# A change to a kernel

A Trainium2 kernel in raw Bass. Each change is traced through the code before it is run; then its result is given, and at the end why.

## The inputs

From the reference program:

~~~python
kernel_name = 'mk_gnn_resnorm_d2_gnn_r8_4a3870'
~~~

The reference program's inputs, by name, type and shape:

~~~text
x: float32 [12500, 64]
src: int32 [200000]
dst: int32 [200000]
edge_attr_32: float32 [200000, 32]
edge_type_8: int32 [200000]
L0_gnn_u: float32 [16, 32]
L0_gnn_W1: float32 [192, 64]
L0_gnn_b1: float32 [64]
L0_gnn_W2: float32 [160, 64]
L0_gnn_b2: float32 [64]
L1_gnn_fc_weight: float32 [8, 64, 64]
L1_gnn_attn_weight: float32 [8, 128, 1]
~~~

## The kernel

This version passes the check below. Parts that the changes do not touch are left out, as marked.

~~~python
import concourse.bass as bass
from concourse import mybir
from contextlib import ExitStack
F32 = mybir.dt.float32
BF16 = mybir.dt.bfloat16
I32 = mybir.dt.int32
ALU = mybir.AluOpType
ACT = mybir.ActivationFunctionType
AXX = mybir.AxisListType.X
P = 128
N = 12500
D = 64
DE = 32
R = 8
E = 200000
NB = -(-N // P)
NP = NB * P
NT = -(-E // P)
O = 8
TO = -(-NT // O)
EP = TO * O * P
NTP = TO * O
SO = -(-(NT + NB - 1) // (4 * O)) * 4
# ... lines 24 to 34 stand in the diff
class Chain:
    def __init__(self, e, sem):
        self.e, self.sem = e, sem
# ... lines 38 to 45 stand in the diff
    v = t[0:shape[0], 0:n]
    return v.rearrange("p (a b) -> p a b", b=shape[2]) if len(shape) == 3 else v
def phase_inputs(nc, A):
    with ExitStack() as ctx:
        sem = lambda n: ctx.enter_context(nc.semaphore(n))
        sb = lambda n, s, d: ctx.enter_context(nc.sbuf_tensor(n, s, d))
# ... lines 52 to 64 left out
        s_chk, s_w, s_z, s_id, s_v, s_pe, s_pc, s_b0 = (sem(n) for n in (
# ... lines 66 to 68 left out
        def _(e):
# ... lines 70 to 73 left out
            e.dma_start(awb[:, :, :], A.aw_in.rearrange("r c z -> (r c z)").partition_broadcast(D)
                        .rearrange("p (r c) -> p r c", r=R)).then_inc(s_w, 16)
# ... lines 76 to 89 left out
        def _(e):
# ... lines 91 to 95 left out
            e.memset(A.ident[:, :], 0.0).then_inc(s_z, 1)
            e.wait_ge(s_z, 1)
            e.affine_select(out=A.ident[:, :], in_=A.ident[:, :], compare_op=ALU.not_equal, fill=1.0,
                            base=0, pattern=[[-1, P]], channel_multiplier=1)
# ... lines 100 to 106 left out
        def _(e):
            done = Chain(e, s_v)
            e.wait_ge(s_chk, 32)
            done(e.tensor_tensor(out=gt[:, :], in0=cur[:, :], in1=nxt[:, :], op=ALU.is_gt))
            done(e.tensor_reduce(out=cnt[:, :], in_=gt[:, :], axis=AXX, op=ALU.add))
# ... lines 112 to 125 stand in the diff
            e.wait_ge(s_b0, 16)
            done(e.tensor_tensor(out=A.rhs0[D:D + 1, 0:2 * D], in0=pu[D:D + 1, :], in1=bb[D:D + 1, :], op=ALU.add))
            done(e.memset(A.rhs0[D:D + 1, D:2 * D], 0.0))
            done(e.tensor_tensor(out=A.b2row[0:1, :], in0=pu0[0:1, D:2 * D], in1=A.b2row[0:1, :], op=ALU.add))
        @block.tensor
        def _(e):
# ... lines 132 to 139 left out
    return e.snap(r, min_val=0, max_val=EP)
def phase_order(nc, A):
    with ExitStack() as ctx:
        sem = lambda n: ctx.enter_context(nc.semaphore(n))
        sb = lambda n, s, d: ctx.enter_context(nc.sbuf_tensor(n, s, d))
# ... lines 145 to 157 left out
        s_cp, s_ld, s_v, s_lo, s_oh, s_cnt, s_ea, s_ef, s_pos = (sem("or_" + n) for n in (
            "copied loaded dve lower oh cnt ea ea_free pos").split())
        s_sc = [sem(f"or_scattered{k}") for k in range(4)]
# ... lines 161 to 163 left out
        def _(e):
# ... lines 165 to 179 left out
        def _(e):
            bad = descends(e, A, "or_pool")
            with e.If(bad > 0):
                e.memset(lower[:, :], 1.0).then_inc(s_lo, 1)
                e.wait_ge(s_lo, 1)
                e.affine_select(out=lower[:, :], in_=lower[:, :], compare_op=ALU.is_gt, fill=0.0,
                                base=0, pattern=[[1, P]], channel_multiplier=-1).then_inc(s_lo, 1)
                with e.Fori(0, NTP) as t:
                    take(e, s_pos)
                    for k, (col, to) in enumerate(((cols[0], A.dst_s), (cols[1], A.src_s), (cols[2], A.typ_s), (ea, A.ea_s))):
                        src = ea[:, :] if k == 3 else A.or_col[:, k:k + 1]
# ... lines 191 to 193 left out
        def _(e):
# ... lines 195 to 225 left out
        def _(e):
# ... lines 227 to 233 left out
def phase_slots(nc, A):
# ... lines 235 to 237 left out
    with ExitStack() as ctx:
        sem = lambda n: ctx.enter_context(nc.semaphore(n))
        sb = lambda n, s, d: ctx.enter_context(nc.sbuf_tensor(n, s, d))
# ... lines 241 to 246 left out
        on = sb("ones_row", [1, NT], F32)
# ... lines 248 to 259 left out
        tg = sb("typ_rows", [P, SC, P], I32)
        df = sb("dst_f", [P, SC, P], F32)
        tf = sb("typ_f", [P, SC, P], F32)
# ... lines 263 to 269 stand in the diff
        ps = [ctx.enter_context(nc.psum_tensor(f"ps_slots{i}", [P, 512], F32)) for i in range(8)]
        s_ld, s_g, s_v, s_p, s_pe, s_dm, s_rw, s_rb, s_done = (sem(n) for n in (
            "sl_load", "sl_gather", "sl_dve", "sl_pool", "sl_pe", "sl_out", "sl_row", "sl_rowback", "sl_dve_to_pe"))
        s_idx = sem("sl_idx")
        s_row2 = sem("sl_row2")
        s_tab = sem("sl_tab")
# ... lines 276 to 280 left out
        def _(e):
# ... lines 282 to 291 left out
            e.dma_start(A.brow[0:1, :], A.rows_d[0:1, :]).then_inc(s_row2, 16)
            e.dma_start(A.trow[0:1, :], A.rows_d[1:2, :]).then_inc(s_row2, 16)
            e.wait_ge(s_tab, 1)
            e.dma_start(A.typ_d, typ[:, :]).then_inc(s_dm, 16)
# ... lines 296 to 301 left out
        def _(e):
            e.wait_ge(s_idx, 1)
            for c in range(SC):
                for to, of in ((dg, d2), (tg, t2)):
                    e.indirect_dma_start(out=to[:, c, :], out_offset=None, in_=of[:, :],
                                         in_offset=bass.IndirectOffsetOnAxis(ap=tki[:, c:c + 1], axis=0)).then_inc(s_g, 16)
        @block.vector
        def _(e):
# ... lines 310 to 387 left out
        def _(e):
# ... lines 389 to 404 left out
            base = n[0]
            k = 2
            first = 3
            def bank():
                nonlocal k
                k += 1
                if k - first >= 2:
                    e.wait_ge(s_done, base + k - first - 1)
                return ps[k % 2]
# ... lines 414 to 425 left out
            base = base + (k - first + 1) + 1
# ... lines 427 to 433 left out
def split3(e, done, out3, src, rem, w, n):
    cut = lambda i: out3[:, 0:n, i * w:(i + 1) * w]
    done(e.tensor_copy(cut(0), src))
    done(e.tensor_tensor(out=rem, in0=src, in1=cut(0), op=ALU.subtract))
    done(e.tensor_copy(cut(1), rem))
    done(e.tensor_tensor(out=rem, in0=rem, in1=cut(1), op=ALU.subtract))
    done(e.tensor_copy(cut(2), rem))
def phase_nodes0(nc, A):
    G4 = [(b, min(4, NB - b)) for b in range(0, NB, 4)]
    with ExitStack() as ctx:
        sem = lambda n: ctx.enter_context(nc.semaphore(n))
        sb = lambda n, s, d: ctx.enter_context(nc.sbuf_tensor(n, s, d))
# ... lines 446 to 457 left out
        def _(e):
# ... lines 459 to 474 left out
        def _(e):
            for g, (b0, n) in enumerate(G4):
# ... lines 477 to 481 left out
                e.copy(A32[:, b0:b0 + n, :], pa[g % 2][:, 0:n, :]).then_inc(s_a, 1)
        @block.vector
        def _(e):
# ... lines 485 to 491 left out
            e.wait_ge(s_a, len(G4))
# ... lines 493 to 495 left out
        def _(e):
            for g, (b0, n) in enumerate(G4):
                e.wait_ge(s_b, g + 1)
                e.dma_start(Bv[:, b0:b0 + n, :], Bst[:, g % 2, 0:n, :]).then_inc(s_bdma[g % 2], 16)
            for i in range(2):
                e.wait_ge(s_bdma[i], 16 * len(range(i, len(G4), 2)))
def drive(e, emit, last_lag):
    static = lambda s: emit(s, s % Q, s // Q, lambda lag: 0 <= s - lag < SO, lambda ahead: s + ahead < TO)
    first = -(-last_lag // Q)
    last = TO // Q - 1
    for s in range(first * Q):
        static(s)
    on = lambda x: True
    with e.Fori(first, last) as turn:
        for q in range(Q):
            emit(turn * Q + q, q, turn, on, on)
    for s in range(last * Q, SO + last_lag):
        static(s)
def weave(*streams):
    streams = list(streams)
    while streams:
        for g in list(streams):
            if next(g, streams) is streams:
                streams.remove(g)
def load_regs(e, regs, row, s):
    e.reg_load(regs, row[0:1, bass.ds(s * O, O)])
def phase_layer0(nc, A):
    with ExitStack() as ctx:
        sem = lambda n: ctx.enter_context(nc.semaphore(n))
# ... lines 525 to 546 stand in the diff
        s_ix = sem("l0_ix")
        block = ctx.enter_context(nc.Block())
# ... lines 549 to 551 left out
        def _(e):
            e.dma_start(idx[:, :], A.ix0_d).then_inc(s_ix, 16)
            e.sem_inc(S["ea_free"], Q)
            bad = descends(e, A, "l0_sp")
            def emit(s, q, turn, on, tile):
                if tile(0):
                    take(e, S["ea_free"])
                    with e.If(bad == 0):
                        e.dma_start(ea[:, q, :, :], eav[:, bass.ds(s * O, O), :]).then_inc(s_ea[q], 16)
                    with e.Else():
                        e.dma_start(ea[:, q, :, :], eas[:, bass.ds(s * O, O), :]).then_inc(s_ea[q], 16)
            drive(e, emit, 0)
        @block.gpsimd
        def _(e):
            def emit(s, q, turn, on, tile):
                if tile(0):
                    take(e, S["ir_full"])
                    for j in range(O):
                        e.indirect_dma_start(out=G[:, q, j, :], out_offset=None, in_=A.Btab[:, :],
                                             in_offset=bass.IndirectOffsetOnAxis(ap=ir[:, q, j:j + 1], axis=0)).then_inc(s_g[q], 16)
            drive(e, emit, 0)
        @block.scalar
        def _(e):
# ... lines 575 to 595 stand in the diff
            drive(e, emit, 3)
# ... lines 597 to 605 stand in the diff
                    take(e, S["eat_full"])
                    e.sem_inc(S["ea_free"], 1)
                if tile(0):
# ... lines 609 to 684 stand in the diff
    done(e.tensor_scalar(out=mean, in0=mean, scalar1=1.0 / D, scalar2=None, op0=ALU.mult))
    done(e.tensor_tensor(out=y, in0=y, in1=mean.unsqueeze(2).to_broadcast([P, n, D]), op=ALU.subtract))
    done(e.tensor_tensor(out=x2, in0=y, in1=y, op=ALU.mult))
    done(e.tensor_reduce(out=var, in_=x2, axis=AXX, op=ALU.add))
    act_sqrt()
    done(e.reciprocal(out=var, in_=var))
    done(e.tensor_tensor(out=x2, in0=y, in1=var.unsqueeze(2).to_broadcast([P, n, D]), op=ALU.mult))
def phase_mid(nc, A):
    G4 = [(b, min(4, NB - b)) for b in range(0, NB, 4)]
    LNB = 14
    assert NB % LNB == 0
    with ExitStack() as ctx:
        sem = lambda n: ctx.enter_context(nc.semaphore(n))
        sb = lambda n, s, d: ctx.enter_context(nc.sbuf_tensor(n, s, d))
# ... lines 699 to 706 stand in the diff
        pm = [bank(ctx, nc, f"q_h{i}", [P, 4, D]) for i in range(2)]
# ... lines 708 to 717 stand in the diff
                if g >= 2:
                    e.wait_ge(s_xt, g - 1)
                for j in range(n):
                    last = e.transpose(pt[g % 2][:, j, :], A.XA[:, b0 + j, 0:2 * D], A.ident[:, :])
# ... lines 722 to 730 left out
            for g, (b0, n) in enumerate(G4):
                e.wait_ge(s_x1, -(-(b0 + n) // LNB))
# ... lines 733 to 738 left out
                for j in range(n):
                    b = b0 + j
                    if b >= 2:
# ... lines 742 to 748 stand in the diff
            for g, (b0, n) in enumerate(G4):
                e.wait_ge(s_pt, g + 1)
                if g >= 2:
                    e.wait_ge(s_h, g - 1)
                e.copy(xaT[:, g % 2, 0:n, :], pt[g % 2][:, 0:n, :]).then_inc(s_xt, 1)
# ... lines 754 to 761 left out
            for g, (b0, n) in enumerate(G4):
                e.wait_ge(s_pt1, g + 1)
                if g >= 2:
                    e.wait_ge(s_z0, 4 * (g - 1))
                e.copy(x1T[0:D, g % 2, 0:n, :], pt[g % 2][0:D, 0:n, :]).then_inc(s_x1t, 1)
# ... lines 767 to 779 stand in the diff
                e.scalar_tensor_tensor(out=Y[:, b0:b0 + n, :], in0=pm[g % 2][:, 0:n, :], scalar=0.0,
                                       in1=A.XA[:, b0:b0 + n, 0:D], op0=ALU.max, op1=ALU.add).then_inc(s_y, 1)
            e.wait_ge(s_y, len(G4))
            for i in range(NB // LNB):
                def root():
                    e.sem_inc(s_sq, 1)
                    e.wait_ge(s_sd, i + 1)
# ... lines 787 to 825 stand in the diff
        mr = sb("mrun", [P, Q * O + 1], F32)
        m3 = sb("m3", [P, 2, O, 3], BF16)
        rem = sb("mrem", [P, O], F32)
        fd = sb("fd", [P, Q, O], F32)
        ff = sb("ff", [P, Q, O], F32)
# ... lines 831 to 845 stand in the diff
        block = ctx.enter_context(nc.Block())
        @block.sync
        def _(e):
            e.dma_start(idx[:, :], A.ix1_d).then_inc(s_ix, 16)
            e.dma_start(typ[:, :], A.typ_d).then_inc(s_ix, 16)
# ... lines 851 to 853 left out
        def _(e):
            def emit(s, q, turn, on, tile):
                if tile(0):
                    take(e, S["ir_full"])
                    for j in range(O):
                        e.indirect_dma_start(out=G[:, q, j, :], out_offset=None, in_=A.Ztab[:, :],
                                             in_offset=bass.IndirectOffsetOnAxis(ap=ir[:, q, j:j + 1], axis=0)).then_inc(s_g[q], 16)
            drive(e, emit, 0)
        @block.scalar
        def _(e):
            done = Chain(e, S["act"])
            e.wait_ge(s_ix, 48)
            for q in range(Q):
                e.copy(ir[:, q, :], idx[:, q * O:(q + 1) * O]).then_inc(S["ir_full"], 1)
            e.sem_inc(S["ring_free"], LEAD)
            def emit(s, q, turn, on, tile):
                if on(4):
                    r, o = (q - 4) % Q, q % 2
                    take(e, S["fd_full"])
                    e.activation(ff[:, r, :], fd[:, r, :], ACT.Exp).then_inc(S["ff_full"], 1)
                    take(e, S["ed_full"])
                    done(e.activation(ex[:, o, :], ed[:, o, :], ACT.Exp))
                    take(e, S["ohx_free"])
                    for j in range(O):
                        ins = e.activation(OHx[:, o, j, :], OH[:, r, j, :], ACT.Copy, scale=ex[:, o, j:j + 1])
                    done(ins)
# ... lines 880 to 892 stand in the diff
            drive(e, emit, 4)
        @block.tensor
        def _(e):
            breg = [e.alloc_register(f"l1pb{j}") for j in range(O)]
            treg = [e.alloc_register(f"l1pt{j}") for j in range(O)]
            e.sem_inc(S["oh_free"], Q)
            e.sem_inc(S["ohx_free"], 2)
            e.sem_inc(S["ohe_free"], 2)
            def emit(s, q, turn, on, tile):
                if on(3):
                    take(e, S["ohe_full"])
                    for h in range(2):
                        take(e, S[f"x_free{h}"])
                        for j in range(4):
# ... lines 907 to 919 stand in the diff
                    if tile(-2):
                        take(e, S["ring_full"])
                    take(e, S["e_used"])
                    for j in range(O):
# ... lines 924 to 939 stand in the diff
                    take(e, S["s_free"])
                    for j in range(O):
# ... lines 942 to 947 stand in the diff
            for h in range(2):
                e.sem_inc(S[f"x_free{h}"], 1)
            drive(e, emit, 4)
        @block.vector
        def _(e):
            done = Chain(e, S["dve"])
            breg = [e.alloc_register(f"l1vb{j}") for j in range(O)]
            e.wait_ge(s_ix, 48)
            done(e.memset(mr[:, :], 0.0))
            done(e.memset(A.acc1[:, :, :], 0.0))
            def emit(s, q, turn, on, tile):
# ... lines 959 to 965 stand in the diff
                if on(5):
                    load_regs(e, breg, A.brow, s - 5)
                    take(e, S["ff_full"])
                    take(e, S["s_full"])
                    e.sem_inc(S["ohx_free"], 1)
                    e.sem_inc(S["ring_free"], 1)
                    for j in range(O):
                        b = e.snap(breg[j], min_val=0, max_val=NB)
                        acc = A.acc1[:, bass.ds(b, 1), :]
# ... lines 975 to 993 stand in the diff
                    part = lambda i: m3[:, (q - 3) % 2, :, i:i + 1]
                    if r == 0:
                        e.tensor_copy(mr[:, 0:1], mr[:, Q * O:Q * O + 1])
                    for h in range(2):
                        take(e, S[f"x_full{h}"])
                        e.tensor_reduce(out=ms[:, 4 * h:4 * h + 4], in_=pX[h][:, :, :], axis=AXX, op=ALU.max).then_inc(S["dve"], 1)
# ... lines 1000 to 1002 left out
                    e.tensor_tensor_scan(out=run, data0=cont[:, bass.ds((s - 3) * O, O)], data1=ms[:, :], initial=mr[:, r * O:r * O + 1],
                                         op0=ALU.mult, op1=ALU.max).then_inc(S["dve"], 1)
                    yield
                    after()
                    e.tensor_copy(part(0), run.unsqueeze(2)).then_inc(S["dve"], 1)
                    e.tensor_tensor(out=fd[:, r, :], in0=last, in1=cont[:, bass.ds((s - 3) * O, O)], op=ALU.mult).then_inc(S["fdm"], 1)
                    yield
                    after()
                    e.tensor_tensor(out=rem[:, :].unsqueeze(2), in0=run.unsqueeze(2), in1=part(0), op=ALU.subtract).then_inc(S["dve"], 1)
                    take(e, S["fdm"])
                    e.tensor_tensor(out=fd[:, r, :], in0=fd[:, r, :], in1=run, op=ALU.subtract).then_inc(S["fd_full"], 1)
                    yield
                    after()
                    e.tensor_copy(part(1), rem[:, :].unsqueeze(2)).then_inc(S["dve"], 1)
                    yield
                    after()
                    e.tensor_tensor(out=part(2), in0=rem[:, :].unsqueeze(2), in1=part(1), op=ALU.subtract).then_inc(S["m3_full"], 1)
                    yield
                if on(2):
# ... lines 1022 to 1024 left out
                    e.tensor_tensor(out=pr[:, :, :].rearrange("p s (a r) -> p s a r", r=R),
                                    in0=pE[:, :, :].rearrange("p s (a r) -> p s a r", r=R),
                                    in1=TY[:, :, :].unsqueeze(2).to_broadcast([P, O, 3, R]), op=ALU.mult).then_inc(S["dve"], 1)
# ... lines 1028 to 1030 left out
                    e.tensor_reduce(out=ev[:, r, :], in_=pr[:, :, :], axis=AXX, op=ALU.add).then_inc(S["dve"], 1)
                    yield
                    after()
                    take(e, S["ohe_free"])
# ... lines 1035 to 1050 stand in the diff
    with ExitStack() as ctx:
        sem = lambda n: ctx.enter_context(nc.semaphore(n))
        sb = lambda n, s, d: ctx.enter_context(nc.sbuf_tensor(n, s, d))
# ... lines 1054 to 1057 left out
        s_v, s_sq, s_sd, s_o, s_od = (sem("out_" + n) for n in ("dve", "sq", "sd", "ready", "dma"))
# ... lines 1059 to 1061 left out
        def _(e):
# ... lines 1063 to 1075 left out
        def _(e):
# ... lines 1077 to 1080 left out
        def _(e):
# ... lines 1082 to 1089 left out
    pass
def build(nc, A):
    with ExitStack() as ctx:
# ... lines 1093 to 1103 stand in the diff
        A.or_col = sb("or_col", [P, 3], I32)
# ... lines 1105 to 1111 stand in the diff
        A.acc1 = A.XA[:, :, D:2 * D + 1]
        phase_inputs(nc, A)
        phase_order(nc, A)
        phase_slots(nc, A)
        with ExitStack() as c1:
            A.A3 = sb("A3", [P, NB + 1, 3 * D], BF16, c1)
# ... lines 1118 to 1122 left out
def kernel(**inputs):
# ... lines 1124 to 1127 left out
    A = Arrays()
# ... lines 1129 to 1151 left out
    dr = lambda n, s, d: nc.dram_tensor(n, s, d, kind="Internal").ap()
    A.dst_s = dr("dst_s", (NTP, P), I32)
    A.src_s = dr("src_s", (NTP, P), I32)
    A.typ_s = dr("typ_s", (NTP, P), I32)
    A.ea_s = dr("ea_s", (EP, DE), F32)
# ... lines 1157 to 1163 stand in the diff
    A.out = nc.dram_tensor("out_x", (N, D), F32, kind="ExternalOutput").ap()
    build(nc, A)
    return run(nc, [feed], core_ids=[0]).results[0]["out_x"]
~~~

## The check

Each version is built for the chip and then run in the instruction-level simulator with its race detector on. The run must end, and the outputs must be finite and agree with the reference within bounds. A version can fail by a data race, a semaphore race, a deadlock, NaN or inf, wrong values, a read of memory that it has not written, or a refusal by the build. The simulator fills memory that was never written with NaN and refuses most reads of bytes that still belong to an earlier tile.

## Change 1, to the kernel above

~~~diff
--- before.py
+++ after.py
@@ -24,11 +24,12 @@
 NS = SO * O
 SC = NS // P
 RING = 160
-ZW = D + 2
+ZW = D + 3
 DST_PAD = 16000
 EPS = 1e-5
 Q = 4
 LEAD = RING // O - (2 * O - 2 + NB - 1) // O
+assert LEAD > 5
 assert NS >= NT + NB - 1 and NS % P == 0 and TO % Q == 0 and SO % Q == 0
 def take(e, sem, n=1):
     e.wait_ge(sem, n).then_inc(sem, -n)
@@ -38,8 +39,8 @@
     def __call__(self, ins):
         ins.then_inc(self.sem, 1)
         take(self.e, self.sem)
-def bank(ctx, nc, name, shape):
-    t = ctx.enter_context(nc.psum_tensor(name, [P, 512], F32))
+def bank(ctx, nc, name, shape, dtype=F32):
+    t = ctx.enter_context(nc.psum_tensor(name, [P, 512 if dtype is F32 else 1024], dtype))
     n = 1
     for w in shape[1:]:
         n *= w
@@ -112,14 +113,16 @@
             e.wait_ge(s_id, 1)
             e.sem_inc(s_pe, 1)
             done(e.memset(A.rhs1[:, :], 0.0))
-            z8 = A.rhs1[:, 0:R * ZW].rearrange("i (r c) -> i r c", c=ZW)
+            done(e.tensor_copy(A.iota_h[:, :], A.iota[:, :]))
+            done(e.tensor_copy(A.ident_h[:, :], A.ident[:, :]))
+            z8 = A.rhs1[:, 0:R * (D + 1)].rearrange("i (r c) -> i r c", c=D + 1)
             done(e.memset(z8[D:D + 1, :, D:D + 1], 1.0))
             e.wait_ge(s_w, 16 * 14)
             done(e.tensor_copy(z8[0:D, :, 0:D], fct[:, :, :]))
             for half in range(2):
                 done(e.tensor_tensor(out=prod[:, :, :], in0=fct[:, :, :],
                                      in1=awb[:, :, half * D:(half + 1) * D], op=ALU.mult))
-                out = z8[0:D, :, D + 1:D + 2] if half == 0 else A.rhs1[0:D, R * ZW:R * ZW + R]
+                out = A.rhs1[0:D, R * (D + 1 + half):R * (D + 2 + half)]
                 done(e.tensor_reduce(out=out, in_=prod[:, :, :], axis=AXX, op=ALU.add))
             e.wait_ge(s_pc, 1)
             done(e.tensor_copy(A.flag[0:1, 0:1], pcnt[0:1, 0:1]))
@@ -263,7 +266,7 @@
         junk = df[:, :, :].rearrange("p c k -> p (c k)")[:, 0:NT]
         snat = sb("src_nat", [P, SC, P], I32)
         tnat = sb("typ_nat", [P, SC, P], I32)
-        typ = sb("typ_slot", [P, NS], F32)
+        typ = sb("typ_slot", [P, NS], BF16)
         ix0 = sb("idx_src", [P, NTP], I32)
         ix1 = sb("idx_z", [P, NTP], I32)
         contb = sb("cont_b", [P, NS], F32)
@@ -525,22 +528,23 @@
         sb = lambda n, s, d: ctx.enter_context(nc.sbuf_tensor(n, s, d))
         pb = lambda n, s: bank(ctx, nc, n, s)
         ring = sb("ring0", [P, RING, D], F32)
-        OH = sb("oh0", [P, Q, O, P], F32)
-        OHT = sb("oht0", [P, Q, O, P], BF16)
+        OH = sb("oh0", [P, Q, O, P], BF16)
+        OHT = sb("oht0", [P, 2, O, P], BF16)
         G = sb("g0", [P, Q, O, D], F32)
         idx = sb("idx0", [P, NTP], I32)
         ir = sb("ir0", [P, Q, O], I32)
-        msg = sb("msg", [P, 2, O, D], F32)
+        pre = sb("pre", [P, 2, O, D], F32)
+        rem = sb("msg_rem", [P, 2, O, D], F32)
+        msg3 = sb("msg3", [P, 2, 3, O, D], BF16)
         ea = sb("ea", [P, Q, O, DE], F32)
         eaT = sb("eaT", [P, 2, 2, P], F32)
-        pT = [pb(f"p0_t{h}", [P, 4, P]) for h in range(2)]
+        pT = [bank(ctx, nc, f"p0_t{h}", [P, O, P], BF16) for h in range(2)]
         pE = pb("p0_ea", [P, 2, P])
         pC = pb("p0_c", [P, O, D])
-        pM = pb("p0_m", [P, O, D])
-        pS = pb("p0_s", [P, O, D])
-        names = ("oh_full oh_free t_full0 t_full1 oht_full oht_free ea_full ea_free eap_full eap_free "
-                 "eat_full c_full c_free base_full ring_free m_full msg_full msg_free s_full s_free "
-                 "g_free ir_full dve").split()
+        pM = [pb(f"p0_m{h}", [P, O, D]) for h in range(2)]
+        pS = [pb(f"p0_s{h}", [P, O, D]) for h in range(2)]
+        names = ("oh_full t_full oht_full eap_full eat_full ea_free c_full c_free base_full ring_free m_full m_free "
+                 "pre_full hi_full rem_full mid_full msg_full s_full s_free g_free ir_full base acc pre").split()
         S = {n: sem("l0_" + n) for n in names}
         s_g = [sem(f"l0_g{q}") for q in range(Q)]
         s_ea = [sem(f"l0_ea{q}") for q in range(Q)]
@@ -575,21 +579,20 @@
             e.wait_ge(s_ix, 16)
             for q in range(Q):
                 e.copy(ir[:, q, :], idx[:, q * O:(q + 1) * O]).then_inc(S["ir_full"], 1)
-            e.sem_inc(S["oht_free"], Q)
-            e.sem_inc(S["msg_free"], 2)
             def emit(s, q, turn, on, tile):
+                o = (q - 3) % 2
+                if on(1):
+                    take(e, S["t_full"])
+                    e.copy(OHT[:, (q - 1) % 2, :, :], pT[(q - 1) % 2][:, :, :]).then_inc(S["oht_full"], 1)
                 if on(3):
-                    take(e, S["m_full"])
-                    take(e, S["msg_free"])
-                    e.activation(msg[:, (q - 3) % 2, :, :], pM[:, :, :], ACT.Relu).then_inc(S["msg_full"], 1)
+                    take(e, S["pre_full"])
+                    e.activation(msg3[:, o, 0, :, :], pre[:, o, :, :], ACT.Relu).then_inc(S["hi_full"], 1)
                 if tile(0):
                     take(e, S["eap_full"])
                     e.copy(eaT[:, q % 2, :, :], pE[:, :, :]).then_inc(S["eat_full"], 1)
-                if on(1):
-                    take(e, S["oht_free"])
-                    for h in range(2):
-                        take(e, S[f"t_full{h}"])
-                        e.copy(OHT[:, (q - 1) % Q, 4 * h:4 * h + 4, :], pT[h][:, :, :]).then_inc(S["oht_full"], 1)
+                if on(3):
+                    take(e, S["rem_full"])
+                    e.copy(msg3[:, o, 1, :, :], rem[:, o, :, :]).then_inc(S["mid_full"], 1)
                 if on(1) and tile(Q - 1):
                     take(e, S["g_free"])
                     e.copy(ir[:, (q - 1) % Q, :], idx[:, bass.ds((s + Q - 1) * O, O)]).then_inc(S["ir_full"], 1)
@@ -597,9 +600,15 @@
         @block.tensor
         def _(e):
             breg = [e.alloc_register(f"l0pb{j}") for j in range(O)]
-            treg = [e.alloc_register(f"l0pt{j}") for j in range(O)]
-            e.sem_inc(S["oh_free"], Q)
             def emit(s, q, turn, on, tile):
+                if on(4):
+                    take(e, S["msg_full"])
+                    take(e, S["s_free"])
+                    for j in range(O):
+                        for part in range(3):
+                            last = e.matmul(pS[q % 2][:, j, :], OH[:, (q - 4) % Q, j, :], msg3[:, q % 2, part, j, :],
+                                            start=(part == 0), stop=(part == 2))
+                    last.then_inc(S["s_full"], 1)
                 if tile(0):
                     e.wait_ge(s_ea[q], 16 * turn + 16)
                 if on(1) and tile(-1):
@@ -609,76 +618,96 @@
                     for h in range(2):
                         last = e.transpose(pE[:, h, :], ea[:, q, 4 * h:4 * h + 4, :].rearrange("p t f -> p (t f)"), A.ident[:, :])
                     last.then_inc(S["eap_full"], 1)
-                if on(2):
-                    take(e, S["oht_full"], 2)
                 if on(1):
                     take(e, S["oh_full"])
-                    for h in range(2):
-                        for j in range(4):
-                            last = e.transpose(pT[h][:, j, :], OH[:, (q - 1) % Q, 4 * h + j, :], A.ident[:, :])
-                        last.then_inc(S[f"t_full{h}"], 1)
+                    for j in range(O):
+                        last = e.transpose(pT[(q - 1) % 2][:, j, :], OH[:, (q - 1) % Q, j, :], A.ident_h[:, :])
+                    last.then_inc(S["t_full"], 1)
                 if on(1) and tile(-1):
                     take(e, S["c_free"])
                     for h in range(2):
                         last = e.matmul(pC[:, 4 * h:4 * h + 4, :], eaT[:, (q - 1) % 2, h, :], A.W1c4[:, :], start=True, stop=True)
                     last.then_inc(S["c_full"], 1)
-                if on(3):
-                    take(e, S["msg_full"])
                 if on(2):
                     load_regs(e, breg, A.brow, s - 2)
-                    load_regs(e, treg, A.trow, s - 2)
-                    if tile(-2):
-                        take(e, S["base_full"])
+                    take(e, S["oht_full"])
+                    take(e, S["m_free"])
                     for j in range(O):
                         b = e.snap(breg[j], min_val=0, max_val=NB)
-                        t = e.snap(treg[j], min_val=0, max_val=RING - 1)
                         for part in range(3):
-                            e.matmul(pM[:, j, :], OHT[:, (q - 2) % Q, j, :], A.A3[:, bass.ds(b, 1), part * D:(part + 1) * D],
-                                     start=(part == 0), stop=False)
-                        last = e.matmul(pM[:, j, :], A.ident[:, :], ring[:, bass.ds(t, 1), :], start=False, stop=True)
+                            last = e.matmul(pM[q % 2][:, j, :], OHT[:, q % 2, j, :], A.A3[:, bass.ds(b, 1), part * D:(part + 1) * D],
+                                            start=(part == 0), stop=(part == 2))
                     last.then_inc(S["m_full"], 1)
-                if on(3):
-                    e.sem_inc(S["oht_free"], 1)
-                    e.sem_inc(S["ring_free"], 1)
-                    take(e, S["s_free"])
-                    for j in range(O):
-                        last = e.matmul(pS[:, j, :], OH[:, (q - 3) % Q, j, :], msg[:, (q - 3) % 2, j, :], start=True, stop=True)
-                    last.then_inc(S["s_full"], 1)
-            drive(e, emit, 3)
+            drive(e, emit, 4)
         @block.vector
         def _(e):
-            done = Chain(e, S["dve"])
             breg = [e.alloc_register(f"l0vb{j}") for j in range(O)]
+            treg = [e.alloc_register(f"l0vt{j}") for j in range(O)]
             e.sem_inc(S["c_free"], 1)
-            e.sem_inc(S["s_free"], 1)
+            e.sem_inc(S["s_free"], 2)
+            e.sem_inc(S["m_free"], 2)
             e.sem_inc(S["ring_free"], LEAD)
-            def emit(s, q, turn, on, tile):
-                if on(4):
-                    load_regs(e, breg, A.brow, s - 4)
-                    take(e, S["s_full"])
-                    e.sem_inc(S["oh_free"], 1)
-                    e.sem_inc(S["msg_free"], 1)
+            def sums(s, q, on):
+                if on(5):
+                    load_regs(e, breg, A.brow, s - 5)
                     for j in range(O):
                         b = e.snap(breg[j], min_val=0, max_val=NB)
                         acc = A.XA[:, bass.ds(b, 1), D:2 * D]
-                        done(e.tensor_tensor(out=acc, in0=acc, in1=pS[:, j:j + 1, :], op=ALU.add))
+                        if j:
+                            take(e, S["acc"])
+                        e.tensor_tensor(out=acc, in0=acc, in1=pS[(q - 5) % 2][:, j:j + 1, :], op=ALU.add).then_inc(S["acc"], 1)
+                        yield
+                    take(e, S["acc"])
                     e.sem_inc(S["s_free"], 1)
+                if on(4):
+                    take(e, S["s_full"])
                 if on(0):
-                    take(e, S["oh_free"])
-                    e.tensor_tensor(out=OH[:, q, :, :], in0=A.iota[:, :].unsqueeze(1).to_broadcast([P, O, P]),
+                    e.tensor_tensor(out=OH[:, q, :, :], in0=A.iota_h[:, :].unsqueeze(1).to_broadcast([P, O, P]),
                                     in1=A.dstl[:, bass.ds(s * O, O)].unsqueeze(2).to_broadcast([P, O, P]),
                                     op=ALU.is_equal).then_inc(S["oh_full"], 1)
+                    yield
+            def messages(s, q, turn, on, tile):
+                o = (q - 3) % 2
+                if on(3):
+                    load_regs(e, treg, A.trow, s - 3)
+                    take(e, S["m_full"])
+                    if tile(-3):
+                        take(e, S["base_full"])
+                    for j in range(O):
+                        t = e.snap(treg[j], min_val=0, max_val=RING - 1)
+                        last = e.tensor_tensor(out=pre[:, o, j:j + 1, :], in0=pM[(q - 3) % 2][:, j:j + 1, :], in1=ring[:, bass.ds(t, 1), :], op=ALU.add)
+                        if j == O - 1:
+                            last.then_inc(S["pre"], 1)
+                        yield
+                    take(e, S["pre"])
+                    e.sem_inc(S["pre_full"], 1)
+                    e.sem_inc(S["m_free"], 1)
+                    e.sem_inc(S["ring_free"], 1)
                 if on(1) and tile(-1):
                     r = (q - 1) % Q
                     n = turn if q else turn - 1
                     e.wait_ge(s_g[r], 16 * O * n + 16 * O)
                     take(e, S["c_full"])
                     take(e, S["ring_free"])
-                    done(e.tensor_tensor(out=ring[:, bass.ds(((s - 1) * O) % RING, O), :], in0=G[:, r, :, :], in1=pC[:, :, :], op=ALU.add))
+                    e.tensor_tensor(out=ring[:, bass.ds(((s - 1) * O) % RING, O), :], in0=G[:, r, :, :], in1=pC[:, :, :], op=ALU.add).then_inc(S["base"], 1)
+                    yield
+                if on(3):
+                    take(e, S["hi_full"])
+                    e.scalar_tensor_tensor(out=rem[:, o, :, :], in0=pre[:, o, :, :], scalar=0.0, in1=msg3[:, o, 0, :, :],
+                                           op0=ALU.max, op1=ALU.subtract).then_inc(S["rem_full"], 1)
+                    yield
+                if on(1) and tile(-1):
+                    take(e, S["base"])
                     e.sem_inc(S["base_full"], 1)
                     e.sem_inc(S["c_free"], 1)
                     e.sem_inc(S["g_free"], 1)
-            drive(e, emit, 4)
+                if on(3):
+                    take(e, S["mid_full"])
+                    e.tensor_tensor(out=msg3[:, o, 2, :, :], in0=rem[:, o, :, :], in1=msg3[:, o, 1, :, :], op=ALU.subtract).then_inc(S["msg_full"], 1)
+                    yield
+            def emit(s, q, turn, on, tile):
+                weave(messages(s, q, turn, on, tile), sums(s, q, on))
+            drive(e, emit, 5)
 def layernorm(e, act_sqrt, done, y, x2, st, n):
     mean, var = st
     done(e.tensor_reduce(out=mean, in_=y, axis=AXX, op=ALU.add))
@@ -699,8 +728,8 @@
         Y = sb("Y", [P, NB, D], F32)
         xaT = sb("xaT", [P, 2, 4, P], F32)
         x1T = sb("x1T", [D + 1, 2, 4, P], F32)
-        Zst = sb("Z_stage", [P, 4, R * ZW], F32)
-        S2 = sb("S2", [P, NB, R], F32)
+        Zst = sb("Z_stage", [P, 2, 4, R, ZW], F32)
+        S12 = sb("S12", [P, NB, 2 * R], F32)
         mean = sb("mean", [P, LNB], F32)
         var = sb("var", [P, LNB], F32)
         pt = [bank(ctx, nc, f"q_t{i}", [P, 4, P]) for i in range(2)]
@@ -708,10 +737,12 @@
         pz = [bank(ctx, nc, f"q_z{i}", [P, 512]) for i in range(4)]
         s_pt, s_xt, s_h, s_y, s_v, s_on, s_sq, s_sd, s_x1, s_pt1, s_x1t, s_z0, s_zv, s_za = (sem("mid_" + n) for n in (
             "pt xt h y dve ones sqrt_in sqrt_out x1 pt1 x1t z zv za").split())
-        s_zd = [sem(f"mid_zd{i}") for i in range(4)]
+        s_zd = [sem(f"mid_zd{i}") for i in range(2)]
+        s_zg = sem("mid_zg")
         block = ctx.enter_context(nc.Block())
         Zv = A.Ztab.rearrange("(b p r) c -> p b (r c)", p=P, r=R)
-        HALF = R * ZW // 2
+        HALF = R * (D + 1) // 2
+        rel = lambda ap: ap.rearrange("p (r c) -> p r c", c=D + 1)
         @block.tensor
         def _(e):
             for g, (b0, n) in enumerate(G4):
@@ -742,7 +773,7 @@
                         e.wait_ge(s_zv, b - 1)
                         e.wait_ge(s_za, b - 1)
                     e.matmul(pz[2 * (b % 2)][:, 0:HALF], x1T[:, g % 2, j, :], A.rhs1[:, 0:HALF], start=True, stop=True)
-                    e.matmul(pz[2 * (b % 2) + 1][:, 0:HALF + R], x1T[:, g % 2, j, :], A.rhs1[:, HALF:2 * HALF + R],
+                    e.matmul(pz[2 * (b % 2) + 1][:, 0:HALF + 2 * R], x1T[:, g % 2, j, :], A.rhs1[:, HALF:2 * HALF + 2 * R],
                              start=True, stop=True).then_inc(s_z0, 1)
         @block.scalar
         def _(e):
@@ -767,13 +798,14 @@
                 for j in range(n):
                     b = b0 + j
                     e.wait_ge(s_z0, b + 1)
-                    if b >= 4:
-                        e.wait_ge(s_zd[b % 4], 16 * (b // 4))
-                    e.copy(S2[:, b, :], pz[2 * (b % 2) + 1][:, HALF:HALF + R])
-                    e.copy(Zst[:, b % 4, HALF:2 * HALF], pz[2 * (b % 2) + 1][:, 0:HALF]).then_inc(s_za, 1)
+                    if g >= 2:
+                        e.wait_ge(s_zd[g % 2], 16 * (g // 2))
+                    e.copy(S12[:, b, :], pz[2 * (b % 2) + 1][:, HALF:HALF + 2 * R])
+                    e.copy(Zst[:, g % 2, j, R // 2:R, 0:D + 1], rel(pz[2 * (b % 2) + 1][:, 0:HALF])).then_inc(s_za, 1)
         @block.vector
         def _(e):
             done = Chain(e, s_v)
+            done(e.memset(Zst[:, :, :, :, D + 1:D + 3], 0.0))
             e.memset(x1T[D:D + 1, :, :, :], 1.0).then_inc(s_on, 1)
             for g, (b0, n) in enumerate(G4):
                 e.wait_ge(s_h, g + 1)
@@ -787,39 +819,50 @@
                 sl = slice(i * LNB, (i + 1) * LNB)
                 layernorm(e, root, done, Y[:, sl, :], A.x1[:, sl, :], (mean[:, :], var[:, :]), LNB)
                 e.sem_inc(s_x1, 1)
-            for b in range(NB):
-                e.wait_ge(s_z0, b + 1)
-                if b >= 4:
-                    e.wait_ge(s_zd[b % 4], 16 * (b // 4))
-                done(e.tensor_copy(Zst[:, b % 4, 0:HALF], pz[2 * (b % 2)][:, 0:HALF]))
-                e.sem_inc(s_zv, 1)
+            for g, (b0, n) in enumerate(G4):
+                for j in range(n):
+                    b = b0 + j
+                    e.wait_ge(s_z0, b + 1)
+                    if g >= 2:
+                        e.wait_ge(s_zd[g % 2], 16 * (g // 2))
+                    e.tensor_copy(Zst[:, g % 2, j, 0:R // 2, 0:D + 1], rel(pz[2 * (b % 2)][:, 0:HALF])).then_inc(s_zv, 1)
+                e.wait_ge(s_za, b0 + n)
+                parts = Zst[:, g % 2, 0:n, :, D + 1:D + 3].bitcast(BF16)
+                src = S12[:, b0:b0 + n, 0:R].unsqueeze(3)
+                done(e.tensor_copy(parts[:, :, :, 0:1], src))
+                done(e.tensor_tensor(out=src, in0=src, in1=parts[:, :, :, 0:1], op=ALU.subtract))
+                done(e.tensor_copy(parts[:, :, :, 1:2], src))
+                done(e.tensor_tensor(out=parts[:, :, :, 2:3], in0=src, in1=parts[:, :, :, 1:2], op=ALU.subtract))
+                e.sem_inc(s_zg, 1)
+            e.wait_ge(s_zv, NB)
             done(e.memset(A.S23[:, NB:NB + 1, :], 0.0))
-            e.wait_ge(s_za, NB)
-            split3(e, done, A.S23, S2[:, :, :], S2[:, :, :], R, NB)
+            split3(e, done, A.S23, S12[:, :, R:2 * R], S12[:, :, R:2 * R], R, NB)
         @block.sync
         def _(e):
-            for b in range(NB):
-                e.wait_ge(s_zv, b + 1)
-                e.wait_ge(s_za, b + 1)
-                e.dma_start(Zv[:, b, :], Zst[:, b % 4, :]).then_inc(s_zd[b % 4], 16)
-            for i in range(4):
-                e.wait_ge(s_zd[i], 16 * len(range(i, NB, 4)))
+            for g, (b0, n) in enumerate(G4):
+                e.wait_ge(s_zg, g + 1)
+                e.wait_ge(s_zv, b0 + n)
+                e.wait_ge(s_za, b0 + n)
+                e.dma_start(Zv[:, b0:b0 + n, :], Zst[:, g % 2, 0:n, :, :].rearrange("p b r c -> p b (r c)")).then_inc(s_zd[g % 2], 16)
+            for i in range(2):
+                e.wait_ge(s_zd[i], 16 * len(range(i, len(G4), 2)))
 def phase_layer1(nc, A):
     with ExitStack() as ctx:
         sem = lambda n: ctx.enter_context(nc.semaphore(n))
         sb = lambda n, s, d: ctx.enter_context(nc.sbuf_tensor(n, s, d))
         pb = lambda n, s: bank(ctx, nc, n, s)
-        ring = sb("ring1", [P, RING, ZW], F32)
-        OH = sb("oh1", [P, Q, O, P], F32)
+        ring = sb("ring1", [P, RING, D + 1], F32)
+        ring_s = sb("ring1s", [P, RING, 3], BF16)
+        OH = sb("oh1", [P, Q, O, P], BF16)
         OHT = sb("oht1", [P, Q, O, P], BF16)
         OHe = sb("ohe", [P, 2, O, P], F32)
         OHx = sb("ohx", [P, 2, O, P], F32)
         G = sb("g1", [P, Q, O, ZW], F32)
         idx = sb("idx1", [P, NTP], I32)
         ir = sb("ir1", [P, Q, O], I32)
-        typ = sb("typ1", [P, NS], F32)
+        typ = sb("typ1", [P, NS], BF16)
         cont = sb("cont1", [P, NS], F32)
-        TY = sb("ty", [P, O, R], F32)
+        TY = sb("ty", [P, O, R], BF16)
         pr = sb("prod", [P, O, 3 * R], F32)
         ev = sb("ev", [P, Q, O], F32)
         ms = sb("mslot", [P, O], F32)
@@ -831,15 +874,15 @@
         md = sb("md", [P, O], F32)
         ed = sb("ed", [P, 2, O], F32)
         ex = sb("ex", [P, 2, O], F32)
-        pT = [pb(f"p1_t{h}", [P, 4, P]) for h in range(2)]
+        pT = [bank(ctx, nc, f"p1_t{h}", [P, O, P], BF16) for h in range(2)]
         pX = [pb(f"p1_x{h}", [P, 4, P]) for h in range(2)]
         pE = pb("p1_e", [P, O, 3 * R])
         pB = pb("p1_b", [P, O, 3])
         pS = [pb(f"p1_s{h}", [P, 4, D + 1]) for h in range(2)]
-        names = ("oh_full oh_free t_full0 t_full1 oht_full "
+        names = ("oh_full oh_free t_full oht_full "
                  "ring_full ring_free e_full e_used ohe_full ohe_free x_full0 x_full1 x_free0 x_free1 m3_full b_full b_free "
                  "fd_full ed_full ex_done ff_full ohx_full ohx_free s_full s_free "
-                 "ir_full dve acc fdm ty act").split()
+                 "ir_full dve acc acc_last fdm ty act").split()
         S = {n: sem("l1_" + n) for n in names}
         s_g = [sem(f"l1_g{q}") for q in range(Q)]
         s_ix = sem("l1_ix")
@@ -880,13 +923,13 @@
                     e.sem_inc(S["ohx_full"], 1)
                     e.sem_inc(S["oh_free"], 1)
                 if on(1):
-                    for h in range(2):
-                        take(e, S[f"t_full{h}"])
-                        e.copy(OHT[:, (q - 1) % Q, 4 * h:4 * h + 4, :], pT[h][:, :, :]).then_inc(S["oht_full"], 1)
+                    take(e, S["t_full"])
+                    e.copy(OHT[:, (q - 1) % Q, :, :], pT[(q - 1) % 2][:, :, :]).then_inc(S["oht_full"], 1)
                 if tile(0):
                     take(e, S["ring_free"])
                     e.wait_ge(s_g[q], 16 * O * turn + 16 * O)
-                    done(e.copy(ring[:, bass.ds((s * O) % RING, O), :], G[:, q, :, :]))
+                    e.copy(ring_s[:, bass.ds((s * O) % RING, O), :], G[:, q, :, D + 1:D + 3].bitcast(BF16)[:, :, 0:3])
+                    done(e.copy(ring[:, bass.ds((s * O) % RING, O), :], G[:, q, :, 0:D + 1]))
                     e.sem_inc(S["ring_full"], 1)
                     if tile(Q):
                         e.copy(ir[:, q, :], idx[:, bass.ds((s + Q) * O, O)]).then_inc(S["ir_full"], 1)
@@ -907,13 +950,12 @@
                             last = e.transpose(pX[h][:, j, :], OHe[:, (q - 3) % 2, 4 * h + j, :], A.ident[:, :])
                         last.then_inc(S[f"x_full{h}"], 1)
                 if on(2):
-                    take(e, S["oht_full"], 2)
+                    take(e, S["oht_full"])
                 if on(1):
                     take(e, S["oh_full"])
-                    for h in range(2):
-                        for j in range(4):
-                            last = e.transpose(pT[h][:, j, :], OH[:, (q - 1) % Q, 4 * h + j, :], A.ident[:, :])
-                        last.then_inc(S[f"t_full{h}"], 1)
+                    for j in range(O):
+                        last = e.transpose(pT[(q - 1) % 2][:, j, :], OH[:, (q - 1) % Q, j, :], A.ident_h[:, :])
+                    last.then_inc(S["t_full"], 1)
                 if on(2):
                     load_regs(e, breg, A.brow, s - 2)
                     load_regs(e, treg, A.trow, s - 2)
@@ -924,16 +966,9 @@
                         b = e.snap(breg[j], min_val=0, max_val=NB)
                         t = e.snap(treg[j], min_val=0, max_val=RING - 1)
                         e.matmul(pE[:, j, :], OHT[:, (q - 2) % Q, j, :], A.S23[:, bass.ds(b, 1), :], start=True, stop=False)
-                        last = e.matmul(pE[:, j, 0:R], A.ident[:, :], ring[:, bass.ds(t, 1), D + 1:D + 2].to_broadcast([P, 1, R]),
+                        last = e.matmul(pE[:, j, :], A.ident_h[:, :], ring_s[:, bass.ds(t, 1), :].rearrange("p a i -> p (a i)").unsqueeze(2).to_broadcast([P, 3, R]),
                                         start=False, stop=True)
                     last.then_inc(S["e_full"], 1)
-                if on(3):
-                    take(e, S["m3_full"])
-                    e.sem_inc(S["ohe_free"], 1)
-                    take(e, S["b_free"])
-                    for j in range(O):
-                        last = e.matmul(pB[:, j, :], OHT[:, (q - 3) % Q, j, :], m3[:, (q - 3) % 2, j, :], start=True, stop=True)
-                    last.then_inc(S["b_full"], 1)
                 if on(4):
                     load_regs(e, treg, A.trow, s - 4)
                     take(e, S["ohx_full"])
@@ -942,6 +977,13 @@
                         t = e.snap(treg[j], min_val=0, max_val=RING - 1)
                         last = e.matmul(pS[j // 4][:, j % 4, :], OHx[:, q % 2, j, :], ring[:, bass.ds(t, 1), 0:D + 1], start=True, stop=True)
                     last.then_inc(S["s_full"], 1)
+                if on(3):
+                    take(e, S["m3_full"])
+                    e.sem_inc(S["ohe_free"], 1)
+                    take(e, S["b_free"])
+                    for j in range(O):
+                        last = e.matmul(pB[:, j, :], OHT[:, (q - 3) % Q, j, :], m3[:, (q - 3) % 2, j, :], start=True, stop=True)
+                    last.then_inc(S["b_full"], 1)
             e.sem_inc(S["b_free"], 1)
             e.sem_inc(S["s_free"], 1)
             e.sem_inc(S["e_used"], 1)
@@ -959,7 +1001,7 @@
                 weave(sums(s, q, on), scores(s, q, on))
             def sums(s, q, on):
                 if on(2):
-                    e.tensor_tensor(out=TY[:, :, :], in0=A.iota[:, 0:R].unsqueeze(1).to_broadcast([P, O, R]),
+                    e.tensor_tensor(out=TY[:, :, :], in0=A.iota_h[:, 0:R].unsqueeze(1).to_broadcast([P, O, R]),
                                     in1=typ[:, bass.ds((s - 2) * O, O)].unsqueeze(2).to_broadcast([P, O, R]),
                                     op=ALU.is_equal).then_inc(S["ty"], 1)
                     yield
@@ -975,19 +1017,29 @@
                         if j:
                             take(e, S["acc"])
                         e.scalar_tensor_tensor(out=acc, in0=acc, scalar=ff[:, (q - 5) % Q, j:j + 1],
-                                               in1=pS[j // 4][:, j % 4:j % 4 + 1, :], op0=ALU.mult, op1=ALU.add).then_inc(S["acc"], 1)
+                                               in1=pS[j // 4][:, j % 4:j % 4 + 1, :], op0=ALU.mult, op1=ALU.add).then_inc(
+                                                   S["acc" if j < O - 1 else "acc_last"], 1)
                         yield
+                    take(e, S["acc_last"])
+                    e.sem_inc(S["s_free"], 1)
                 if on(0):
                     take(e, S["oh_free"])
-                    e.tensor_tensor(out=OH[:, q, :, :], in0=A.iota[:, :].unsqueeze(1).to_broadcast([P, O, P]),
+                    e.tensor_tensor(out=OH[:, q, :, :], in0=A.iota_h[:, :].unsqueeze(1).to_broadcast([P, O, P]),
                                     in1=A.dstl[:, bass.ds(s * O, O)].unsqueeze(2).to_broadcast([P, O, P]),
                                     op=ALU.is_equal).then_inc(S["oh_full"], 1)
                     yield
-                if on(5):
-                    take(e, S["acc"])
-                    e.sem_inc(S["s_free"], 1)
             def scores(s, q, on):
                 after = lambda: take(e, S["dve"])
+                if on(4):
+                    r = (q - 4) % Q
+                    take(e, S["b_full"])
+                    e.tensor_reduce(out=md[:, :], in_=pB[:, :, :], axis=AXX, op=ALU.add).then_inc(S["dve"], 1)
+                    yield
+                    after()
+                    e.sem_inc(S["b_free"], 1)
+                    e.scalar_tensor_tensor(out=ed[:, (q - 4) % 2, :], in0=ev[:, r, :], scalar=0.0, in1=md[:, :],
+                                           op0=ALU.max, op1=ALU.subtract).then_inc(S["ed_full"], 1)
+                    yield
                 if on(3):
                     r = (q - 3) % Q
                     run, last = mr[:, r * O + 1:(r + 1) * O + 1], mr[:, r * O:(r + 1) * O]
@@ -1035,16 +1087,6 @@
                     e.scalar_tensor_tensor(out=OHe[:, (q - 2) % 2, :, :], in0=ev[:, r, :].unsqueeze(2).to_broadcast([P, O, P]), scalar=0.0,
                                            in1=OH[:, r, :, :], op0=ALU.max, op1=ALU.mult).then_inc(S["ohe_full"], 1)
                     yield
-                if on(3):
-                    r = (q - 3) % Q
-                    take(e, S["b_full"])
-                    e.tensor_reduce(out=md[:, :], in_=pB[:, :, :], axis=AXX, op=ALU.add).then_inc(S["dve"], 1)
-                    yield
-                    after()
-                    e.sem_inc(S["b_free"], 1)
-                    e.scalar_tensor_tensor(out=ed[:, (q - 3) % 2, :], in0=ev[:, r, :], scalar=0.0, in1=md[:, :],
-                                           op0=ALU.max, op1=ALU.subtract).then_inc(S["ed_full"], 1)
-                    yield
             drive(e, emit, 5)
 def phase_out(nc, A):
     LNB = 14
@@ -1093,11 +1135,13 @@
         sb = lambda n, s, d, c=ctx: c.enter_context(nc.sbuf_tensor(n, s, d))
         A.ident = sb("ident", [P, P], F32)
         A.iota = sb("iota", [P, P], F32)
+        A.iota_h = sb("iota_h", [P, P], BF16)
+        A.ident_h = sb("ident_h", [P, P], BF16)
         A.kcol = sb("kcol", [P, SC], F32)
         A.ones = sb("ones", [P, P], F32)
         A.epsb = sb("epsb", [P, 1], F32)
         A.rhs0 = sb("rhs0", [D + 1, 2 * D], F32)
-        A.rhs1 = sb("rhs1", [D + 1, R * ZW + R], F32)
+        A.rhs1 = sb("rhs1", [D + 1, R * (D + 3)], F32)
         A.W2ab = sb("W2ab", [P, D], F32)
         A.W1c4 = sb("W1c4", [P, 4 * D], F32)
         A.b2row = sb("b2row", [1, D], F32)
@@ -1105,7 +1149,7 @@
         A.flag = sb("flag", [1, 1], I32)
         A.brow = sb("brow", [1, NS], I32)
         A.trow = sb("trow", [1, NS], I32)
-        A.dstl = sb("dstl", [P, NS], F32)
+        A.dstl = sb("dstl", [P, NS], BF16)
         A.S23 = sb("S23", [P, NB + 1, 3 * R], BF16)
         A.XA = sb("XA", [P, NB + 1, 2 * D + 1], F32)
         A.x1 = A.XA[:, 0:NB, 0:D]
@@ -1157,7 +1201,7 @@
     A.rows_d = dr("rows_d", (2, NS), I32)
     A.ix0_d = dr("ix0_d", (P, NTP), I32)
     A.ix1_d = dr("ix1_d", (P, NTP), I32)
-    A.typ_d = dr("typ_d", (P, NS), F32)
+    A.typ_d = dr("typ_d", (P, NS), BF16)
     A.cont_d = dr("cont_d", (P, NS), F32)
     A.Btab = dr("Btab", (NP, D), F32)
     A.Ztab = dr("Ztab", (NP * R, ZW), F32)
~~~

### Trace

1. Hunks in order.
- Constants: `ZW` 66 to 67; `assert LEAD > 5`; `bank` takes a dtype.
- phase_inputs: new `iota_h`, `ident_h`; `rhs1` is laid out as 8×65 columns, then 8, then 8.
- phase_slots: `typ` becomes BF16.
- layer0: OH is bf16, OHT has 2 slots, `pre`/`rem`/`msg3` are new, pT/pM/pS have two banks each, the semaphore list changes, and the ring add moves from PE to Vector.
- mid: Zst has two group slots, plus S12, `s_zg` and packed bf16 parts.
- layer1: `ring_s`, bf16 OH/typ/TY, pT in two bf16 banks, `acc_last`, pS ahead of pB, and md/ed moved to lag 4.
- build: `iota_h`, `ident_h`, rhs1 width, bf16 `dstl` and `typ_d`.

2. Constants. NB=98, NT=1563, TO=196, NTP=1568. SO=ceil(1660/32)*4=208, so NS=1664 and SC=13. LEAD = 20 - 111//8 = 20-13 = 7, so the assert holds. TO and SO are multiples of 4.

3. Do the PSUM banks fit? Layer0 has 2 pT + pE + pC + 2 pM + 2 pS = 8. Layer1 has 2 pT + 2 pX + pE + pB + 2 pS = 8. A bf16 pT is 8·128·2 = 2048 bytes, one bank. The Trainium skill's PSUM page says a transpose writes its input dtype, in aligned pairs for 2-byte elements; each run is 128 elements at an even start, so every element lands at its own address. bf16 OH with `ident_h` is consistent.

4. Space. Layer0 drops 8192 (OH), 4096 (OHT) and 3328 (dstl), drops msg (4096), and adds 14336 (pre, rem, msg3) and 512; it shrinks. Layer1 shrinks by more. Mid grows about 12 KiB, but its printed large buffers (XA 51 KB, Y 25 KB, Zst 17 KB and the rest) stay far below layer0's sum.

5. rhs1. `z8` covers 0..519, `half` 0 writes 520..527 and `half` 1 writes 528..535; the width is 8·67=536. The memset precedes. In mid HALF=260, so bank 0 takes relations 0..3 and bank 1 takes 260 columns plus 16 scores, 276 in all. `S12[:, b, 0:8]` holds the half-0 score (formerly column D+1), and 8:16 the S2 that goes to S23. The order is kept.

6. `iota_h` and `ident_h` are copied after `e.wait_ge(s_id, 1)`. The writer of `A.iota` and the increment of `s_id` stand in left-out lines, so this is not decided by the print. Integers up to 127 are exact in bf16.

7. bf16 `dstl`: can rounding make a false match? Values up to 256 are exact, larger ones round to at least 256, negatives stay negative, and pads are thousands away. The lines that compute dstl are left out; if it is a final result, rounding is harmless. `typ` to `typ_d` to `typ1` is BF16 at every end, so the sync DMAs do not cast.

8. Layer0, OH without `oh_free`. Vector at step s runs `take(e, S["s_full"])` under on(4) before writing OH[q]. That s_full belongs to step s-4, whose matmuls are the last reader of the same slot. At s=4 it is slot 0; at s=207 it is the s_full of 203. Closed by that take.

9. OHT with two slots and pT. Scalar writes OHT[(s-1)%2] after `t_full` of s-1, issued in PE step s. The pM matmuls reading slot s-3 are in PE step s-1, earlier in program order; the tensor-engine page states matmuls complete in program order. PE overwrites pT[(s-1)%2] at step s, having taken oht_full of s-3 at step s-1. Both hold.

10. pM and pS. m_free starts at 2: PE takes s-1 by step s, while Vector has given s-3 by step s-1, so 2+s-3 suffices. s_free starts at 2: PE takes s-3, with 2+s-5 given by Vector step s-1. Vector reads pS[(s-5)%2] while PE writes pS[(s-4)%2]; these are different banks. The same parity holds for pM.

11. Does Vector's woven order deadlock? Step s rounds 1 to 8 are eight `pre` adds (m_full of s-3, from PE step s-1) and eight acc adds. Round 9 takes c_full of s-1 from PE step s, which needs msg_full of s-4 (Vector step s-1), oh_full of s-1 and eat_full of s-1 (Scalar step s-1). Then s_full of s-4 comes from the start of PE step s. hi_full comes from Scalar step s after t_full of s-1, PE step s. mid_full sits after eap_full of s, given early in PE step s. Scalar's g_free wait comes last, after Vector has incremented it. No cycle at s=1, at a middle step or in the tail.

12. Ring in layer0. ring_free at step s has 7+(s-2) given against s takes. Writing tile s-1 replaces s-21, and slots not yet processed reach back about 13 steps. The reads end with `take(e, S["pre"])` on the last add; Vector is strict FIFO by the Trainium skill. The read after write passes through `base`, then base_full, which precedes use at lag 3 (tile s-3 was written at step s-2).

13. pre, rem, msg3. `rem` reads `pre` after the pre take and hi after hi_full. The msg op reads rem after mid_full, which follows Scalar's take of rem_full. Scalar rewrites msg3[o] only after pre_full, which follows m_full of s-3 at the end of PE step s-1, after the pS matmuls of s-5. The three parts rebuild relu to fp32 level. No vector op takes two PSUM inputs.

14. Mid. G4 has 25 groups, the last with n=2. At g=2 both writers wait s_zd[0]≥16, at g=3 s_zd[1]≥16, at g=24 s_zd[0]≥192 for 12 earlier DMAs. `parts` is [P,n,8,4] bf16, and column 3 keeps the initial zero. Vector waits `s_za` ≥ b0+n before reading S12; Scalar's two copies are in FIFO order. Sync waits for zg, zv and za. The totals 13 and 12 match. PE's pz waits b-1 still hold with direct `s_zv` increments.

15. Layer1 scores. `ring_s` is [P,160,3]; the broadcast [P,3,8] gives 24 columns, the layout of S23 (part·8 + r), so the reduction sums all parts. Scalar writes ring_s just before `done` of the ring copy, so ring_full covers both. G columns 65:67 bitcast to four halves, three used.

16. Layer1 ordering. Vector step s first takes b_full of s-4 (PE step s-1), then ed; Scalar step s takes it, then ohx; PE step s pS then pB. b_free: PE needs s-2, 1+(s-3) available. s_free is given by Vector step s after s_full of s-5. oh_free from Scalar step s needs ed, issued in round 2, before OH in `sums`. ev slot (q-4)%4 is overwritten two steps later. ed parity q%2 matches Scalar's o. `acc` gets 7 increments and 7 takes; acc_last 1 and 1. There is no cycle.

17. Names. Every S key used in printed layer0 code (t_full, base, acc, pre, m_free and so on) is in the list; nothing still asks for t_full0, oh_free or dve there.

18. Weighing. No fault was found in the printed lines. The riskiest new access is Vector's unguarded-looking write of OH[q], closed by `take(e, S["s_full"])` at on(4). The residual risk lies in the left-out phase_slots computation of dstl and in the writer of iota. The forecast is a pass.

Verdict before the run: it passes the check (chance of passing: 83 in 100).

### Result

The version deadlocked.

~~~text
DeadlockException: Deadlock detected!
simulate(): machine quiescent with 5 timeline(s) still parked — deadlock:
  Core 0: ACT waits for DVE, DVE waits for ACT.
  The program has branches, so an instruction said to be still to come may never run.
  Core 0: ACT is stuck at I-15505 (EventSemaphore, just before kernel.py:918): l1_ed_full (Sem211) is 0 and must be >= 1. DVE I-22359 (TensorScalarPtr, kernel.py:1040) would add 1, but comes 4 instructions after I-22355, where DVE is stuck; 27 more instructions would add to it.
  Core 0: DVE is stuck at I-22355 (EventSemaphore, just before kernel.py:1027): l1_oh_free (Sem194) is 0 and must be >= 1. ACT I-15519 (EventSemaphore, just before kernel.py:927) would add 1, but comes 14 instructions after I-15505, where ACT is stuck; 23 more instructions would add to it.
  Core 0: PE is stuck at I-16667 (EventSemaphore, just before kernel.py:978): l1_ohx_full (Sem214) is 0 and must be >= 1. ACT I-15518 (EventSemaphore, just before kernel.py:927) would add 1, but comes 13 instructions after I-15505, where ACT is stuck; 23 more instructions would add to it.
  Core 0: SP is stuck at I-26313 (EventSemaphore, just before kernel.py:1128): barrier_Pool_Activation_PE_DVE_SP_release (Sem97) is 0 and must be >= 1. PL I-26316 (EventSemaphore) would add 4, but comes 141 instructions after I-15254, where PL is stuck; 1 more instruction would add to it.
  ... the rest is left out
~~~

## Trying a fix

ACT waits for `l1_ed_full`; DVE, four instructions short of `ed`, waits for `l1_oh_free`, which ACT adds only after taking `ed_full`. This fits s=4. OH writes 0 to 3 spend the Q=4 credits, so OH of step 4 needs Scalar step 4's `oh_free`. `weave` runs `sums` first. Round 1 issues TY and the md reduction. In round 2 `on(5)` is false, so `sums` goes straight to `take(e, S["oh_free"])`, ahead of `ed`. Step 16 counted rounds with the eight adds present. Moving md/ed to `on(4)` set this off: `ed` of tile 0 formerly came in step 3. A repair can hold OH back one round while `on(5)` is false. Swapping the streams would likely put the `ty` take before TY at s=2. Layer0 has no such cycle.

~~~diff
--- before.py
+++ after.py
@@ -1023,4 +1023,6 @@
                     take(e, S["acc_last"])
                     e.sem_inc(S["s_free"], 1)
+                else:
+                    yield
                 if on(0):
                     take(e, S["oh_free"])
~~~

At s=4 round 2 of `sums` is now empty, `ed` is issued in that round, and OH waits in round 3; Scalar can then give `oh_free`. Only steps 0 to 4 change, since `on(5)` holds afterwards, and TY stays in round 1. No count or space changes. From s=5 the adds already hold OH back. The remaining risk is a race or wrong value in layer1 that the deadlock hid; the recounted handshakes show none. Chance of passing: 84 in 100.

The patched version passed the check.

The run confirms that one empty round cures the deadlock in the simulator, and the check found no further fault; the patched version was not run on a chip. All of the change is kept. Only step 4 needs the empty round, not every step where `on(5)` is false. The bare `else:` also yields at steps 0 to 3, where the initial credits suffice, so at steps 2 and 3 OH falls one round later than needed. The remark on swapping the streams rests on a left-out `ty` take and was not tried.

## Why change 1 failed

The rule comes from the code: `weave` takes one yield from each stream in turn, and Vector executes in that order (the Trainium skill calls its queue strict FIFO), so a wait in one stream also holds back the other. Before the change, the operation that Scalar waits for was issued under `on(3)`, a Vector step sooner.

A chip would hang too: the waits and in-order streams are the same (not run).

The trace in hindsight. Step 16 went wrong: "oh_free from Scalar step s needs ed, issued in round 2, before OH in `sums`". It named the right pair, but assumed that the eight accumulator rounds are always there. They stand under `if on(5):`, while `ed` moved to `on(4)`.

Printed `static` gives `0 <= s - lag < SO`, false for lag 5 at s=4. "There is no cycle" was therefore false, and no first trip was run for layer1.

Step 11's eight acc rounds before the `s_full` take likewise exist only where lag 5 is on (its `pre` rounds need only lag 3), though layer0's step 4 closes: `take(e, S["s_full"])` depends on `msg_full` from Vector step 3. Step 18 left layer1's weave out of the residual risks.

To carry over. When a change moves a producer to a later lag in woven streams on one in-order engine, list the emission order at each prologue or tail step where some lags' guards are true and others false, especially the step at which the initial semaphore tokens run out.
